# A change to a kernel

A Trainium2 kernel in raw Bass. Each change is traced through the code before it is run; then its result is given, and at the end why.

## The inputs

The reference program's inputs, by name, type and shape:

~~~text
r_dense_features: float32 [512, 128]
ids: int32 [512, 26]
tbl_0: float32 [1000, 128]
tbl_1: float32 [12500, 128]
tbl_2: float32 [1000, 128]
tbl_3: float32 [12500, 128]
tbl_4: float32 [1000, 128]
tbl_5: float32 [1250, 128]
tbl_6: float32 [12500, 128]
tbl_7: float32 [12500, 128]
tbl_8: float32 [125000, 128]
tbl_9: float32 [12500, 128]
tbl_10: float32 [12500, 128]
tbl_11: float32 [12500, 128]
tbl_12: float32 [1250, 128]
tbl_13: float32 [1000, 128]
tbl_14: float32 [1250, 128]
tbl_15: float32 [12500, 128]
tbl_16: float32 [1000, 128]
tbl_17: float32 [1000, 128]
tbl_18: float32 [12500, 128]
tbl_19: float32 [1250, 128]
tbl_20: float32 [1000, 128]
tbl_21: float32 [1000, 128]
tbl_22: float32 [1000, 128]
tbl_23: float32 [1000, 128]
tbl_24: float32 [1000, 128]
tbl_25: float32 [1000, 128]
W_top1: float32 [607, 512]
b_top1: float32 [512]
W_top2: float32 [512, 256]
b_top2: float32 [256]
W_top3: float32 [256, 1]
~~~

## The kernel

This version passes the check below.

~~~python
from contextlib import ExitStack
import concourse.bass as bass
from concourse import mybir
B = 512
D = 128
VOCAB = [1000, 12500, 1000, 12500, 1000, 1250, 12500, 12500, 125000, 12500, 12500, 12500, 1250, 1000,
         1250, 12500, 1000, 1000, 12500, 1250, 1000, 1000, 1000, 1000, 1000, 1000]
NT = len(VOCAB)
F = NT + 1
P = 128
T = B // P
QS = 32
SLOTS = P // 4
H1, H2 = 512, 256
N1, N2 = H1 // P, H2 // P
WARM = 4, 6
HOT_FROM = [0, 0, 0, 0, 0, 0, 0, 2, 2, 2]
HOT = len(HOT_FROM)
EARLY = HOT_FROM.count(0)
HOT_ROWS = min(VOCAB)
HR = 8
HP = HOT_ROWS // HR
HALVES = [slice(0, HR // 2), slice(HR // 2, HR)]
HA = HP // 16 * 16
STEPS = 3 * HR
RAWS = 3
LANDED = 32
SPREAD = [2, 4, 7, HOT]
HOT_TABLES = [i for i in range(NT) if VOCAB[i] == HOT_ROWS][:HOT]
TABLES = HOT_TABLES + [i for i in range(NT) if i not in HOT_TABLES]
FEATURES = [0] + [1 + i for i in TABLES]
FIRST_GATHERED = [sum(t >= start for start in HOT_FROM) for t in range(T)]
ROW0 = [sum(NT - FIRST_GATHERED[u] for u in range(t)) - FIRST_GATHERED[t] for t in range(T)]
ROWS = sum(NT - first for first in FIRST_GATHERED)
GROUPS = [[range(a, min(a + 4, NT)) for a in range(first, NT, 4)] for first in FIRST_GATHERED[:-1]]
HALF = SLOTS // 2
LAST = FIRST_GATHERED[-1]
DUOS = (NT - LAST) // 2
assert LAST + 2 * DUOS == NT
GROUPS.append([range(a, b) for a, b in ((0, 4), (4, DUOS), (DUOS, DUOS + 4), (DUOS + 4, 2 * DUOS - 1), (2 * DUOS - 1, 2 * DUOS))])
LAST_HALF_GROUPS = 2, 5
SHIFTS = (F - 1) // 2
ZROWS = F + SHIFTS
PAIRS = F * SHIFTS
PC = 3
KP = PAIRS // PC
PF = F // PC
GRAM_PARTS = 4
PART = SLOTS // GRAM_PARTS
WHOLE = [(0, F, 0), (F, ZROWS, 0)]
SECOND_END = 2 * PF + SHIFTS
PIECES = [(0, PF, 0), (PF + 1, F, PF + 1), (F, SECOND_END, 0), (SECOND_END, ZROWS, SECOND_END - F)]
PIECES_READ = [1, 3, 4]
KEEP_WARM = 20, 6, 2, 24
AFTER_HOT = [[], [("group", 0, 0)], [("group", 0, 1)], [("dense",)], [("group", 0, 2)], [("group", 0, 3), ("group", 0, 4)], []]
ITEMS = []
for _i in range(EARLY):
    ITEMS += [("hot", _i)] + AFTER_HOT[_i]
ITEMS += [("group", 1, 0), ("group", 1, 1), ("group", 1, 2), ("hot", 7), ("group", 1, 3), ("group", 1, 4)]
ITEMS += [("hot", 8), ("group", 2, 0), ("hot", 9)] + [("group", 2, g) for g in range(1, len(GROUPS[2]))]
ITEMS += [("group", 3, g) for g in range(len(GROUPS[3]))]
BANKS, _turned = [], 0
for _item in ITEMS:
    BANKS.append((2 + _item[1] % 2 if _item[1] <= EARLY else 2) if _item[0] == "hot" else _turned % 2)
    _turned += _item[0] != "hot"
BY_VECTOR = [("group", 3, 1), ("group", 3, 3)]
EYE, B1 = 0, P
PACKED = B1 + N1
def by_vector(item):
    return item in BY_VECTOR
def hot_columns(i):
    return slice(HOT_FROM[i] * P, B)
def copies(n, vector):
    return sum(by_vector(x) == vector for x in ITEMS[: n + 1])
def hot_done(i):
    return ITEMS.index(("hot", i)) + 1
def zs_done(t, c):
    if t < T - 1:
        return len(WHOLE) * (t + 1)
    return len(WHOLE) * t + PIECES_READ[c]
def of_last(n):
    half, duo = divmod(n, DUOS)
    return half, LAST + 2 * duo
def pair_rows():
    rows = []
    for f in range(F):
        for k in range(1, SHIFTS + 1):
            lo, hi = sorted((FEATURES[f], FEATURES[(f + k) % F]))
            rows.append(D + lo * F - lo * (lo + 1) // 2 + hi - lo - 1)
    return rows
def build(nc, dense, ids, cells, stack, hot_ids, hot_rows, tables, w1, w2, b2, w3, packed, out, ids_half):
    fp32, bf16, fp16, i32 = mybir.dt.float32, mybir.dt.bfloat16, mybir.dt.float16, mybir.dt.int32
    ALU = mybir.AluOpType
    ACT = mybir.ActivationFunctionType
    with ExitStack() as ctx:
        def sb(name, shape, dt=fp32):
            return ctx.enter_context(nc.sbuf_tensor(name, shape, dt))
        def pb(name, shape):
            return ctx.enter_context(nc.psum_tensor(name, shape, fp32))
        def sem(name):
            return ctx.enter_context(nc.semaphore(name))
        def top(x):
            return x.bitcast(bf16)[..., 1::2]
        idx = sb("idx", [P, T, NT], i32)
        cell = sb("cell", [P, 2, 2 * DUOS], i32)
        row = sb("row", [P, 2 * DUOS], i32)
        dense_rows = sb("dense_rows", [P, T, D])
        rows = sb("rows", [P, ROWS, D])
        xt = sb("xt", [D, T, P, F])
        xd = sb("xd", [D, T, P])
        small = sb("small", [P, PACKED])
        eye = small[:, EYE : EYE + P]
        b1s = small[:, B1 : B1 + N1]
        hot_row = sb("hot_row", [HP, HR])
        ids_first = sb("ids_first", [1, 2 * B], i32)
        ids16_first = sb("ids16_first", [1, 2 * B], fp16)
        ones16 = sb("ones16", [1, P], fp16)
        ids_rows = sb("ids_rows", [HOT - 2, B], i32)
        ids16 = sb("ids16", [HOT - 2, B], fp16)
        idb = sb("idb", [P, HOT, B], fp16)
        raw = [sb(f"raw{i}", [HP, HR, D]) for i in range(RAWS)]
        rest = [sb(f"rest{i}", [HP, HR, D]) for i in range(2)]
        low = [sb(f"low{i}", [HP, HR, D], bf16) for i in range(2)]
        onehot = [sb(f"onehot{i}", [HP, HR, B], bf16) for i in range(2)]
        idle = sb("idle", [P, 512], bf16)
        zs = sb("zs", [P, ZROWS * QS])
        flat = sb("flat", [P, PAIRS])
        pairs = sb("pairs", [KP, PC, P])
        w1s = sb("w1s", [P, 2 + PC, H1])
        w1d = sb("w1d", [P, H1])
        w2s = sb("w2s", [P, N1, H2])
        b2s = sb("b2s", [P, H2])
        w3s = sb("w3s", [P, H2])
        h1 = sb("h1", [P, N1, P])
        weighted = sb("weighted", [P, H2])
        ysq = sb("ysq", [P, T, QS])
        yt = sb("yt", [P, T, QS])
        p_tr = [pb(f"p_tr{i}", [P, 512]) for i in range(2)]
        p_gram = pb("p_gram", [P, SLOTS * QS])
        p_pair = pb("p_pair", [P, 512])
        p_hot = pb("p_hot", [P, 512])
        p_h1 = pb("p_h1", [P, 512])
        p_h2 = pb("p_h2", [P, 512])
        p_items = p_tr + [p_hot, p_h1]
        p_last_pairs = [p_pair, p_tr[0], p_tr[1]]
        s_ids = sem("s_ids")
        s_cell = sem("s_cell")
        s_row = sem("s_row")
        s_hot_row = sem("s_hot_row")
        s_ids_first = sem("s_ids_first")
        s_ids16_first = sem("s_ids16_first")
        s_ids_rows = sem("s_ids_rows")
        s_ids16 = sem("s_ids16")
        s_ids_half = sem("s_ids_half")
        s_idb = [sem(f"s_idb{i}") for i in range(len(SPREAD) - 1)]
        s_bcast = sem("s_bcast")
        s_idb_first = sem("s_idb_first")
        s_idb_second = sem("s_idb_second")
        s_dense = sem("s_dense")
        s_small = sem("s_small")
        s_w1d_in = sem("s_w1d_in")
        s_w1p = sem("s_w1p")
        s_w2 = sem("s_w2")
        s_w3 = sem("s_w3")
        s_b2 = sem("s_b2")
        s_bias = sem("s_bias")
        s_first_raw = [sem(f"s_first_raw{h}") for h in range(2)]
        s_raw = [sem(f"s_raw{i}") for i in range(RAWS)]
        s_rows = [[sem(f"s_rows{t}_{g}") for g in range(len(GROUPS[t]))] for t in range(T)]
        s_idle = sem("s_idle")
        s_clear = sem("s_clear")
        s_w1d = sem("s_w1d")
        s_rest = sem("s_rest")
        s_low = sem("s_low")
        s_onehot = sem("s_onehot")
        s_tr = sem("s_tr")
        s_act = sem("s_act")
        s_dve = sem("s_dve")
        s_gram = sem("s_gram")
        s_zs = sem("s_zs")
        s_flat = sem("s_flat")
        s_pt = sem("s_pt")
        s_pairs = sem("s_pairs")
        s_pairs_dve = sem("s_pairs_dve")
        s_l1 = sem("s_l1")
        s_h1 = sem("s_h1")
        s_h1_dve = sem("s_h1_dve")
        s_l2 = sem("s_l2")
        s_sum = sem("s_sum")
        s_y = sem("s_y")
        s_out = sem("s_out")
        block = ctx.enter_context(nc.Block())
        def raw_landed(i):
            return s_raw[i % RAWS], LANDED * (i // RAWS + (i % RAWS != 0))
        @block.sync
        def _(sp):
            def load_hot(i):
                table = tables[HOT_TABLES[i]].rearrange("(p k) d -> p k d", k=HR)
                for part in (slice(0, HA), slice(HA, HP)):
                    sp.dma_start(raw[i % RAWS][part, :, :], table[part, :, :]).then_inc(s_raw[i % RAWS], 16)
            def spread_ids(n):
                a, b = SPREAD[n : n + 2]
                rows_of = bass.AP(ids_half.tensor, ids_half.offset + (a - 2) * B, [[0, P], [B, b - a], [1, B]])
                sp.dma_start(idb[:, a:b, :], rows_of).then_inc(s_idb[n], 16)
            sp.dma_start(idx[:, :, :], ids.rearrange("(t p) f -> p t f", p=P)).then_inc(s_ids, 16)
            first = tables[HOT_TABLES[0]].rearrange("(p k) d -> p k d", k=HR)
            for h, half in enumerate(HALVES):
                for part in (slice(0, HA), slice(HA, HP)):
                    sp.dma_start(raw[0][part, half, :], first[part, half, :]).then_inc(s_first_raw[h], 16)
            sp.wait_ge(s_ids16, 1)
            sp.dma_start(ids_half, ids16[:, :]).then_inc(s_ids_half, 16)
            load_hot(1)
            sp.wait_ge(s_ids_half, 16)
            spread_ids(0)
            load_hot(2)
            sp.dma_start(cell[:, :, :], cells).then_inc(s_cell, 16)
            sp.dma_start(dense_rows[:, :, :], dense.rearrange("(t p) d -> p t d", p=P)).then_inc(s_dense, 16)
            spread_ids(1)
            w1_pairs = w1[2 * D :, :].rearrange("(c p) n -> p c n", p=KP)
            w2_rows = w2.rearrange("(k p) n -> p k n", p=P)
            for i in range(RAWS, HOT):
                sp.wait_ge(s_tr, hot_done(i - RAWS))
                load_hot(i)
                if i == RAWS:
                    sp.dma_start(w1s[:, 0:2, :], w1[0 : 2 * D, :].rearrange("(k p) n -> p k n", p=D)).then_inc(s_w1d_in, 16)
                    spread_ids(2)
                elif i <= RAWS + PC:
                    c = i - RAWS - 1
                    sp.dma_start(w1s[0:KP, 2 + c, :], w1_pairs[:, c, :]).then_inc(s_w1p, 16)
                elif i == RAWS + PC + 1:
                    sp.dma_start(w2s[:, :, :], w2_rows).then_inc(s_w2, 16)
            for t in range(T):
                sp.wait_ge(s_y, t + 1)
                sp.dma_start(out[t * P : (t + 1) * P, :].rearrange("(q s) o -> q (s o)", s=QS), yt[0:P:QS, t, :]).then_inc(s_out, 16)
            sp.wait_ge(s_out, 16 * T)
        @block.gpsimd
        def _(pool):
            pool.wait_ge(s_ids, 16)
            for t in range(T - 1):
                for g, group in enumerate(GROUPS[t]):
                    for j in group:
                        pool.indirect_dma_start(
                            rows[:, ROW0[t] + j, :], None, tables[TABLES[j]],
                            bass.IndirectOffsetOnAxis(ap=idx[:, t, j : j + 1], axis=0),
                        ).then_inc(s_rows[t][g], 16)
            pool.wait_ge(s_row, 1)
            for g, group in enumerate(GROUPS[T - 1]):
                for n in group:
                    pool.indirect_dma_start(
                        rows[:, ROW0[T - 1] + LAST + n, :], None, stack,
                        bass.IndirectOffsetOnAxis(ap=row[:, n : n + 1], axis=0),
                    ).then_inc(s_rows[T - 1][g], 16)
        def copy_out(copy, n):
            kind, *which = ITEMS[n]
            bank = p_items[BANKS[n]]
            if kind == "group":
                t, g = which
                if t == T - 1:
                    half, f = of_last(GROUPS[t][g][0])
                    size = 2 * len(GROUPS[t][g])
                    dst = xt[:, t, :, 1 + f : 1 + f + size].rearrange("d (q s) f -> d f q s", s=SLOTS)
                    src = bank[:, 0 : size * P // 2].rearrange("d (f q s) -> d f q s", f=size, s=HALF)
                    return copy(dst[:, :, :, half * HALF : (half + 1) * HALF], src)
                size, f = len(GROUPS[t][g]), 1 + GROUPS[t][g][0]
                dst = xt[:, t, :, f : f + size].rearrange("d b f -> d f b")
                return copy(dst, bank[:, 0 : size * P].rearrange("d (f b) -> d f b", f=size))
            f, t0 = (1 + which[0], HOT_FROM[which[0]]) if which else (0, 0)
            return copy(xt[:, t0:, :, f], bank[:, t0 * P :].rearrange("d (t b) -> d t b", b=P))
        @block.scalar
        def _(act):
            act.dma_start(ids_first[:, :], hot_ids[0:2, :].rearrange("(o a) b -> o (a b)", o=1)).then_inc(s_ids_first, 16)
            act.dma_start(hot_row[:, :], hot_rows).then_inc(s_hot_row, 16)
            act.dma_start(ids_rows[:, :], hot_ids[2:, :]).then_inc(s_ids_rows, 16)
            act.dma_start(small[:, :], packed).then_inc(s_small, 16)
            act.dma_start(b2s[:, :], b2.to_broadcast([P, H2])).then_inc(s_b2, 16)
            act.dma_start(w3s[:, :], w3.to_broadcast([P, H2])).then_inc(s_w3, 16)
            act.wait_ge(s_bcast, 2)
            nc.scalar.copy(idb[0:HP, 1, :], p_tr[1][0:HP, :]).then_inc(s_idb_second, 1)
            def copy_here(*item):
                n = ITEMS.index(item)
                act.wait_ge(s_tr, n + 1)
                if item == ("dense",):
                    nc.scalar.copy(xd[:, :, :], p_items[BANKS[n]][:, :].rearrange("d (t b) -> d t b", b=P))
                copy_out(nc.scalar.copy, n).then_inc(s_act, 1)
            def pick(t, c, end):
                z = zs[:, :]
                shift = 1 if t == T - 1 and c == 0 else QS
                z = bass.AP(z.tensor, z.offset + shift + c * PF * (QS + 1), [z.ap[0], [QS + 1, (end - c) * PF], [shift, SHIFTS]])
                act.wait_ge(s_zs, zs_done(t, end - 1))
                if t:
                    act.wait_ge(s_pt, t)
                once = flat[:, c * KP : end * KP].rearrange("p (f k) -> p f k", k=SHIFTS)
                nc.scalar.copy(once, z).then_inc(s_flat, 1)
            def pairs_out(t):
                act.wait_ge(s_pt, t + 1)
                if t:
                    act.wait_ge(s_l1, t)
                for a, b in ((0, 1), (1, PC)):
                    turned = p_pair[0:KP, a * P : b * P].rearrange("p (c b) -> p c b", b=P)
                    nc.scalar.copy(pairs[:, a:b, :], turned).then_inc(s_pairs, 1)
            def relu(t, outputs):
                act.wait_ge(s_l1, t + 1)
                if t:
                    act.wait_ge(s_l2, t)
                for n in outputs:
                    nc.scalar.activation(h1[:, n, :], p_h1[:, n * P : (n + 1) * P], ACT.Relu,
                                         bias=b1s[:, n : n + 1]).then_inc(s_h1, 1)
            for i in range(EARLY):
                copy_here("hot", i)
                for item in AFTER_HOT[i]:
                    copy_here(*item)
            act.wait_ge(s_small, 16)
            copy_here("group", 1, 0)
            copy_here("group", 1, 1)
            copy_here("group", 1, 2)
            copy_here("hot", 7)
            copy_here("group", 1, 3)
            pick(0, 0, PC)
            copy_here("group", 1, 4)
            pairs_out(0)
            copy_here("hot", 8)
            relu(0, range(N1))
            copy_here("group", 2, 0)
            pick(1, 0, PC)
            pairs_out(1)
            copy_here("hot", 9)
            copy_here("group", 2, 1)
            copy_here("group", 2, 2)
            copy_here("group", 2, 3)
            relu(1, range(N1))
            copy_here("group", 3, 0)
            pick(2, 0, PC)
            pairs_out(2)
            relu(2, range(N1))
            copy_here("group", 3, 2)
            copy_here("group", 3, 4)
            def last_pairs_out(c):
                act.wait_ge(s_pt, T + c)
                nc.scalar.copy(pairs[:, c, :], p_last_pairs[c][0:KP, 0:P]).then_inc(s_pairs, 1)
            pick(T - 1, 0, 1)
            act.wait_ge(s_l1, T - 1)
            last_pairs_out(0)
            pick(T - 1, 1, 2)
            pick(T - 1, 2, 3)
            last_pairs_out(2)
            relu(T - 1, range(N1 // 2))
        @block.vector
        def _(dve):
            nc.vector.memset(idle[:, :], 0.0).then_inc(s_idle, 1)
            nc.vector.memset(ones16[:, :], 1.0)
            dve.wait_ge(s_ids_first, 16)
            nc.vector.tensor_copy(ids16_first[:, :], ids_first[:, :]).then_inc(s_ids16_first, 1)
            dve.wait_ge(s_ids_rows, 16)
            nc.vector.tensor_copy(ids16[:, :], ids_rows[:, :]).then_inc(s_ids16, 1)
            nc.vector.memset(ysq[:, :, :], 0.0)
            dve.wait_ge(s_bcast, 1)
            nc.vector.tensor_copy(idb[0:HP, 0, :], p_tr[0][0:HP, :]).then_inc(s_idb_first, 1)
            dve.wait_ge(s_hot_row, 16)
            def compare(i):
                if i == 0:
                    dve.wait_ge(s_idb_first, 1)
                elif i == 1:
                    dve.wait_ge(s_idb_second, 1)
                else:
                    dve.wait_ge(s_idb[sum(i >= start for start in SPREAD) - 1], 16)
                if i >= 2:
                    dve.wait_ge(s_tr, hot_done(i - 2))
                cols = hot_columns(i)
                for k in range(HR):
                    nc.vector.tensor_scalar(onehot[i % 2][:, k, cols], idb[0:HP, i, cols], hot_row[:, k : k + 1], None,
                                            ALU.is_equal).then_inc(s_onehot, 1)
            def split(i):
                if i:
                    dve.wait_ge(*raw_landed(i))
                for h, half in enumerate(HALVES):
                    if i == 0:
                        dve.wait_ge(s_first_raw[h], LANDED)
                    words = raw[i % RAWS][:, half, :]
                    nc.vector.tensor_sub(rest[i % 2][:, half, :], words, top(words)).then_inc(s_rest, 1)
                for h, half in enumerate(HALVES):
                    dve.wait_ge(s_rest, 2 * i + h + 1)
                    words = rest[i % 2][:, half, :]
                    nc.vector.tensor_sub(low[i % 2][:, half, :], words, top(words)).then_inc(s_low, 1)
            def mixed(i):
                parts = raw[i % RAWS], rest[i % 2], low[i % 2]
                dve.wait_ge(s_idb[sum(i >= start for start in SPREAD) - 1], 16)
                dve.wait_ge(s_tr, hot_done(i - 2))
                cols = hot_columns(i)
                for n in range(4):
                    for k in (2 * n, 2 * n + 1):
                        nc.vector.tensor_scalar(onehot[i % 2][:, k, cols], idb[0:HP, i, cols], hot_row[:, k : k + 1], None,
                                                ALU.is_equal).then_inc(s_onehot, 1)
                    level, h = divmod(n, 2)
                    if n == 0:
                        dve.wait_ge(*raw_landed(i))
                    if level:
                        dve.wait_ge(s_rest, 2 * i + h + 1)
                    words = parts[level][:, HALVES[h], :]
                    nc.vector.tensor_sub(parts[level + 1][:, HALVES[h], :], words, top(words)).then_inc(
                        s_low if level else s_rest, 1)
            def turn_gram(t):
                z = zs[:, :].rearrange("p (g f) -> p g f", f=QS)
                gram = p_gram[:, :].rearrange("p (s g) -> p g s", g=QS)
                dve.wait_ge(s_gram, t + 1)
                if t:
                    dve.wait_ge(s_flat, t)
                for a, b, g in WHOLE if t < T - 1 else PIECES:
                    nc.vector.transpose(z[:, a:b, :], gram[:, g : g + b - a, :]).then_inc(s_zs, 1)
            def copy_here(*item):
                n = ITEMS.index(item)
                dve.wait_ge(s_tr, n + 1)
                copy_out(nc.vector.tensor_copy, n).then_inc(s_dve, 1)
            def bias(t):
                nc.vector.tensor_copy(p_h2[:, 0:H2], b2s[:, :]).then_inc(s_bias, 1)
            def results_out(t):
                if t == 0:
                    dve.wait_ge(s_w3, 16)
                dve.wait_ge(s_l2, t + 1)
                nc.vector.scalar_tensor_tensor(weighted[:, :], p_h2[:, 0:H2], 0.0, w3s[:, :], ALU.max, ALU.mult,
                                               accum_out=ysq[:, t, 0:1]).then_inc(s_sum, 1)
                dve.wait_ge(s_sum, t + 1)
                if t < T - 1:
                    bias(t + 1)
                nc.vector.transpose(yt[:, t, :], ysq[:, t, :]).then_inc(s_y, 1)
            for i in range(HOT - 1):
                if i == 4:
                    nc.vector.memset(p_gram[:, :], 0.0).then_inc(s_clear, 1)
                if i == 6:
                    dve.wait_ge(s_w1d_in, 16)
                    nc.vector.tensor_add(w1d[:, :], w1s[:, 0, :], w1s[:, 1, :]).then_inc(s_w1d, 1)
                if i < EARLY:
                    compare(i)
                    split(i)
                else:
                    mixed(i)
            dve.wait_ge(s_cell, 16)
            nc.vector.tensor_add(row[:, :], cell[:, 0, :], cell[:, 1, :]).then_inc(s_row, 1)
            dve.wait_ge(s_b2, 16)
            bias(0)
            turn_gram(0)
            mixed(9)
            turn_gram(1)
            results_out(0)
            turn_gram(2)
            results_out(1)
            copy_here("group", 3, 1)
            results_out(2)
            copy_here("group", 3, 3)
            turn_gram(3)
            dve.wait_ge(s_pt, T + 1)
            dve.wait_ge(s_l1, T - 1)
            nc.vector.tensor_copy(pairs[:, 1, :], p_last_pairs[1][0:KP, 0:P]).then_inc(s_pairs_dve, 1)
            dve.wait_ge(s_l1, T + 1)
            dve.wait_ge(s_l2, T - 1)
            for n in range(N1 // 2, N1):
                nc.vector.tensor_scalar(h1[:, n, :], p_hot[:, (n - 2) * P : (n - 1) * P], b1s[:, n : n + 1], 0.0,
                                        ALU.add, ALU.max).then_inc(s_h1_dve, 1)
            results_out(T - 1)
        @block.tensor
        def _(pe):
            order = []
            def through(last, *item):
                order.append(item)
                assert ITEMS[len(order) - 1] == item
                last.then_inc(s_tr, 1)
            def bank_free(n):
                if BANKS[n] in BANKS[:n]:
                    last = max(m for m in range(n) if BANKS[m] == BANKS[n])
                    vector = by_vector(ITEMS[last])
                    pe.wait_ge(s_dve if vector else s_act, copies(last, vector))
            def features_copied(t, groups):
                n = max(n for n, x in enumerate(ITEMS) if x[0] == "group" and x[1] == t and x[2] < groups
                        or x[0] == "hot" and HOT_FROM[x[1]] <= t)
                pe.wait_ge(s_act, copies(n, False))
                if copies(n, True):
                    pe.wait_ge(s_dve, copies(n, True))
            def select(i, a=0, b=STEPS):
                n = ITEMS.index(("hot", i))
                cols = hot_columns(i)
                if a == 0:
                    bank_free(n)
                    if i:
                        pe.wait_ge(*raw_landed(i))
                for step in range(a, b):
                    j, k = divmod(step, HR)
                    h = k // (HR // 2)
                    if j == 0 and i < EARLY:
                        pe.wait_ge(s_onehot, HR * i + k + 1)
                    elif step == 0:
                        pe.wait_ge(s_onehot, HR * (i + 1))
                    if k % (HR // 2) == 0:
                        if j == 0 and i == 0:
                            pe.wait_ge(s_first_raw[h], LANDED)
                        elif j == 1:
                            pe.wait_ge(s_rest, 2 * i + h + 1)
                        elif j == 2:
                            pe.wait_ge(s_low, 2 * i + h + 1)
                    part = top(raw[i % RAWS][:, k, :]) if j == 0 else top(rest[i % 2][:, k, :]) if j == 1 else low[i % 2][:, k, :]
                    last = nc.tensor.matmul(p_items[BANKS[n]][:, cols], part, onehot[i % 2][:, k, cols],
                                            start=step == 0, stop=step == STEPS - 1)
                if b == STEPS:
                    through(last, "hot", i)
            def turn_dense():
                n = ITEMS.index(("dense",))
                bank_free(n)
                pe.wait_ge(s_dense, 16)
                for t in range(T):
                    last = nc.tensor.transpose(p_items[BANKS[n]][:, t * P : (t + 1) * P], dense_rows[:, t, :], eye)
                through(last, "dense")
            def turn_group(t, g):
                n = ITEMS.index(("group", t, g))
                if (t, g) == (0, 0):
                    pe.wait_ge(s_idb_first, 1)
                elif (t, g) == (0, 1):
                    pe.wait_ge(s_idb_second, 1)
                bank_free(n)
                pe.wait_ge(s_rows[t][g], 16 * len(GROUPS[t][g]))
                for m, j in enumerate(GROUPS[t][g]):
                    last = nc.tensor.transpose(p_items[BANKS[n]][:, m * P : (m + 1) * P], rows[:, ROW0[t] + j + (LAST if t == T - 1 else 0), :], eye)
                through(last, "group", t, g)
            def gram(t, part):
                if t == T - 1:
                    if part % (GRAM_PARTS // 2) == 0:
                        features_copied(t, LAST_HALF_GROUPS[part // (GRAM_PARTS // 2)])
                elif part == 0:
                    features_copied(t, len(GROUPS[t]))
                if part == 0:
                    if t:
                        pe.wait_ge(s_zs, zs_done(t - 1, PC - 1))
                    else:
                        pe.wait_ge(s_clear, 1)
                for s in range(part * PART, (part + 1) * PART):
                    for q in range(4):
                        x = xt[:, t, q * SLOTS + s, :]
                        last = nc.tensor.matmul(p_gram[q * QS : q * QS + F, s * QS : s * QS + F], x, x, start=True, stop=True)
                if part == GRAM_PARTS - 1:
                    last.then_inc(s_gram, 1)
            def layer1_bank(t, n):
                if t == T - 1 and n >= N1 // 2:
                    return p_hot[:, (n - 2) * P : (n - 1) * P]
                return p_h1[:, n * P : (n + 1) * P]
            def layer1_dense(t, outputs=range(N1)):
                for n in outputs:
                    if n == 0:
                        if t:
                            pe.wait_ge(s_h1, N1 * t)
                        else:
                            pe.wait_ge(s_w1d, 1)
                            pe.wait_ge(s_act, copies(ITEMS.index(("hot", EARLY)), False))
                    nc.tensor.matmul(layer1_bank(t, n), w1d[:, n * P : (n + 1) * P], xd[:, t, :],
                                     start=n == 0 or t == T - 1 and n == N1 // 2, stop=False, skip_group_check=True)
            def turn_pairs(t, c, bank):
                pe.wait_ge(s_flat, t + (c + 1 if t == T - 1 else 1))
                return nc.tensor.transpose(bank, flat[:, c * KP : (c + 1) * KP], eye)
            def turn_all_pairs(t):
                if t:
                    pe.wait_ge(s_pairs, 2 * t)
                for c in range(PC):
                    last = turn_pairs(t, c, p_pair[0:KP, c * P : (c + 1) * P])
                last.then_inc(s_pt, 1)
            def layer1(t, n, c):
                return nc.tensor.matmul(layer1_bank(t, n), w1s[0:KP, 2 + c, n * P : (n + 1) * P], pairs[:, c, :],
                                        start=False, stop=c == PC - 1, skip_group_check=True)
            def layer1_first(t):
                if t == 0:
                    pe.wait_ge(s_w1p, 16 * PC)
                pe.wait_ge(s_pairs, 2 * t + 1)
                for n in range(N1):
                    layer1(t, n, 0)
            def layer1_others(t):
                pe.wait_ge(s_pairs, 2 * t + 2)
                for n in range(N1):
                    for c in range(1, PC):
                        last = layer1(t, n, c)
                last.then_inc(s_l1, 1)
            def layer2(t, k):
                if k == 0:
                    if t == 0:
                        pe.wait_ge(s_w2, 16)
                    pe.wait_ge(s_bias, t + 1)
                if t == T - 1 and k >= N1 // 2:
                    pe.wait_ge(s_h1_dve, k - 1)
                else:
                    pe.wait_ge(s_h1, N1 * t + k + 1)
                last = nc.tensor.matmul(p_h2[:, 0:H2], h1[:, k, :], w2s[:, k, :], start=False, stop=k == N1 - 1, skip_group_check=True)
                if k == N1 - 1:
                    last.then_inc(s_l2, 1)
            def keep_warm(bank, count, columns=512):
                for _ in range(count):
                    nc.tensor.matmul(bank[:, 0:columns], idle[:, 0:P], idle[:, 0:columns], start=True, stop=True)
            pe.wait_ge(s_idle, 1)
            keep_warm(p_h1, WARM[0])
            pe.wait_ge(s_ids16_first, 1)
            for n in range(2):
                nc.tensor.matmul(p_tr[n][0:HP, :], ones16[:, 0:HP], ids16_first[:, n * B : (n + 1) * B],
                                 start=True, stop=True).then_inc(s_bcast, 1)
            keep_warm(p_h1, WARM[1] - 1)
            keep_warm(p_h2, 1)
            for i in range(EARLY):
                select(i)
                if i == 0:
                    pe.wait_ge(s_small, 16)
                for kind, *which in AFTER_HOT[i]:
                    if kind == "dense":
                        turn_dense()
                    else:
                        turn_group(*which)
            select(7, 0, HR)
            for part in range(GRAM_PARTS):
                gram(0, part)
                select(7, HR + 4 * part, HR + 4 * part + 4)
                if part < 3:
                    turn_group(1, part)
            turn_group(1, 3)
            select(8, 0, 2 * HR)
            layer1_dense(0)
            turn_group(1, 4)
            turn_all_pairs(0)
            select(8, 2 * HR)
            layer1_first(0)
            gram(1, 0)
            layer1_others(0)
            gram(1, 1)
            select(9, 0, HR)
            layer2(0, 0)
            layer2(0, 1)
            gram(1, 2)
            turn_group(2, 0)
            gram(1, 3)
            layer2(0, 2)
            layer2(0, 3)
            layer1_dense(1)
            select(9, HR, 2 * HR)
            turn_all_pairs(1)
            select(9, 2 * HR)
            turn_group(2, 1)
            layer1_first(1)
            turn_group(2, 2)
            turn_group(2, 3)
            layer1_others(1)
            gram(2, 0)
            layer2(1, 0)
            layer2(1, 1)
            gram(2, 1)
            turn_group(3, 0)
            layer2(1, 2)
            gram(2, 2)
            layer2(1, 3)
            gram(2, 3)
            layer1_dense(2)
            turn_group(3, 1)
            keep_warm(p_hot, KEEP_WARM[0], P)
            turn_all_pairs(2)
            keep_warm(p_hot, KEEP_WARM[1], P)
            layer1_first(2)
            gram(3, 0)
            layer1_others(2)
            gram(3, 1)
            for k in range(N1):
                layer2(2, k)
            turn_group(3, 2)
            keep_warm(p_hot, KEEP_WARM[3], P)
            turn_group(3, 3)
            layer1_dense(T - 1)
            turn_group(3, 4)
            for part in range(GRAM_PARTS // 2, GRAM_PARTS):
                gram(T - 1, part)
            keep_warm(p_tr[1], KEEP_WARM[2])
            pe.wait_ge(s_pairs, 2 * (T - 1))
            turn_pairs(T - 1, 0, p_last_pairs[0][0:KP, 0:P]).then_inc(s_pt, 1)
            pe.wait_ge(s_pairs, 2 * T - 1)
            layer1(T - 1, 0, 0)
            turn_pairs(T - 1, 1, p_last_pairs[1][0:KP, 0:P]).then_inc(s_pt, 1)
            layer1(T - 1, 1, 0)
            turn_pairs(T - 1, 2, p_last_pairs[2][0:KP, 0:P]).then_inc(s_pt, 1)
            layer1(T - 1, 2, 0)
            layer1(T - 1, 3, 0)
            pe.wait_ge(s_pairs_dve, 1)
            for n in range(N1):
                layer1(T - 1, n, 1)
            pe.wait_ge(s_pairs, 2 * T)
            for n in range(N1):
                last = layer1(T - 1, n, 2)
                if n % 2:
                    last.then_inc(s_l1, 1)
            for k in range(N1):
                layer2(T - 1, k)
def kernel(**inputs):
    import numpy as np
    import concourse.bacc as bacc
    from concourse.bass_utils import run_bass_kernel_spmd as run
    nc = bacc.Bacc("TRN2", target_bir_lowering=False, num_devices=1)
    arrays = {}
    def given(name, a):
        a = np.ascontiguousarray(a)
        arrays[name] = a
        return nc.dram_tensor(name, a.shape, mybir.dt.from_np(a.dtype), kind="ExternalInput").ap()
    w1 = np.asarray(inputs["W_top1"])
    order = list(range(D)) + list(range(w1.shape[0] - D, w1.shape[0])) + pair_rows()
    ids = np.asarray(inputs["ids"])
    base = dict(zip(TABLES[LAST:], np.cumsum([0] + [VOCAB[i] for i in TABLES[LAST:]])))
    slots = np.arange(P).reshape(4, 2, HALF).transpose(1, 0, 2).reshape(2, P // 2)
    cells = np.zeros((P, 2, 2 * DUOS), np.int32)
    for n in range(2 * DUOS):
        half, j = of_last(n)
        for side in range(2):
            table = TABLES[j + side]
            cells[side * P // 2 : (side + 1) * P // 2, 0, n] = ids[(T - 1) * P + slots[half], table]
            cells[side * P // 2 : (side + 1) * P // 2, 1, n] = base[table]
    stack = given("stack", np.concatenate([np.asarray(inputs[f"tbl_{i}"]) for i in TABLES[LAST:]]))
    tables = [given(f"table{i}", inputs[f"tbl_{i}"]) for i in range(NT)]
    rows = np.arange(HOT_ROWS, dtype=np.float32).reshape(HP, HR)
    packed = np.concatenate([np.eye(P, dtype=np.float32), np.asarray(inputs["b_top1"]).reshape(N1, P).T], axis=1)
    args = [
        given("dense", inputs["r_dense_features"]),
        given("ids_", ids[:, TABLES]),
        given("cells", cells),
        stack,
        given("hot_ids", ids[:, HOT_TABLES].T),
        given("hot_rows", rows),
        tables,
        given("w1", w1[order]),
        given("w2", inputs["W_top2"]),
        given("b2", np.asarray(inputs["b_top2"]).reshape(1, H2)),
        given("w3", np.asarray(inputs["W_top3"]).reshape(1, H2)),
        given("packed", packed),
        nc.dram_tensor("out", (B, 1), mybir.dt.float32, kind="ExternalOutput").ap(),
        nc.dram_tensor("ids_half", (HOT - 2, B), mybir.dt.float16).ap(),
    ]
    build(nc, *args)
    return run(nc, [arrays], core_ids=[0]).results[0]["out"]
~~~

## The check

Each version is built for the chip and then run in the instruction-level simulator with its race detector on. The run must end, and the outputs must be finite and agree with the reference within bounds. A version can fail by a data race, a semaphore race, a deadlock, NaN or inf, wrong values, a read of memory that it has not written, or a refusal by the build. The simulator fills memory that was never written with NaN and refuses most reads of bytes that still belong to an earlier tile.

## Change 1, to the kernel above

~~~diff
--- before.py
+++ after.py
@@ -51,7 +51,7 @@
 SECOND_END = 2 * PF + SHIFTS
 PIECES = [(0, PF, 0), (PF + 1, F, PF + 1), (F, SECOND_END, 0), (SECOND_END, ZROWS, SECOND_END - F)]
 PIECES_READ = [1, 3, 4]
-KEEP_WARM = 20, 6, 2, 24
+KEEP_WARM = 20, 25
 AFTER_HOT = [[], [("group", 0, 0)], [("group", 0, 1)], [("dense",)], [("group", 0, 2)], [("group", 0, 3), ("group", 0, 4)], []]
 ITEMS = []
 for _i in range(EARLY):
@@ -386,18 +386,19 @@
                 dve.wait_ge(s_idb[sum(i >= start for start in SPREAD) - 1], 16)
                 dve.wait_ge(s_tr, hot_done(i - 2))
                 cols = hot_columns(i)
-                for n in range(4):
-                    for k in (2 * n, 2 * n + 1):
-                        nc.vector.tensor_scalar(onehot[i % 2][:, k, cols], idb[0:HP, i, cols], hot_row[:, k : k + 1], None,
-                                                ALU.is_equal).then_inc(s_onehot, 1)
-                    level, h = divmod(n, 2)
-                    if n == 0:
+                for k in range(HR):
+                    nc.vector.tensor_scalar(onehot[i % 2][:, k, cols], idb[0:HP, i, cols], hot_row[:, k : k + 1], None,
+                                            ALU.is_equal).then_inc(s_onehot, 1)
+                    level, quarter = divmod(k, 4)
+                    part = slice(2 * quarter, 2 * quarter + 2)
+                    if k == 0:
                         dve.wait_ge(*raw_landed(i))
                     if level:
-                        dve.wait_ge(s_rest, 2 * i + h + 1)
-                    words = parts[level][:, HALVES[h], :]
-                    nc.vector.tensor_sub(parts[level + 1][:, HALVES[h], :], words, top(words)).then_inc(
-                        s_low if level else s_rest, 1)
+                        dve.wait_ge(s_rest, 2 * i + quarter // 2 + 1)
+                    words = parts[level][:, part, :]
+                    last = nc.vector.tensor_sub(parts[level + 1][:, part, :], words, top(words))
+                    if quarter % 2:
+                        last.then_inc(s_low if level else s_rest, 1)
             def turn_gram(t):
                 z = zs[:, :].rearrange("p (g f) -> p g f", f=QS)
                 gram = p_gram[:, :].rearrange("p (s g) -> p g s", g=QS)
@@ -636,6 +637,7 @@
             turn_group(2, 1)
             layer1_first(1)
             turn_group(2, 2)
+            keep_warm(p_hot, KEEP_WARM[1], P)
             turn_group(2, 3)
             layer1_others(1)
             gram(2, 0)
@@ -651,21 +653,19 @@
             turn_group(3, 1)
             keep_warm(p_hot, KEEP_WARM[0], P)
             turn_all_pairs(2)
-            keep_warm(p_hot, KEEP_WARM[1], P)
             layer1_first(2)
             gram(3, 0)
             layer1_others(2)
             gram(3, 1)
-            for k in range(N1):
+            turn_group(3, 2)
+            for k in range(N1 - 1):
                 layer2(2, k)
-            turn_group(3, 2)
-            keep_warm(p_hot, KEEP_WARM[3], P)
             turn_group(3, 3)
-            layer1_dense(T - 1)
             turn_group(3, 4)
+            layer2(2, N1 - 1)
             for part in range(GRAM_PARTS // 2, GRAM_PARTS):
                 gram(T - 1, part)
-            keep_warm(p_tr[1], KEEP_WARM[2])
+            layer1_dense(T - 1)
             pe.wait_ge(s_pairs, 2 * (T - 1))
             turn_pairs(T - 1, 0, p_last_pairs[0][0:KP, 0:P]).then_inc(s_pt, 1)
             pe.wait_ge(s_pairs, 2 * T - 1)
~~~

### Trace

1. The diff, hunk by hunk.
 - `KEEP_WARM` shrinks from four entries to `20, 25`.
 - `mixed` (hot tables 7, 8, 9) interleaves one compare with one two-row `tensor_sub`. It touches `onehot`, `rest`, `low`, `raw`, `s_onehot`, `s_rest`, `s_low`.
 - `keep_warm(p_hot, KEEP_WARM[1], P)` is added between `turn_group(2, 2)` and `turn_group(2, 3)`. It makes 25 matmuls into `p_hot[:, 0:128]`.
 - The tail drops three `keep_warm` calls, moves `turn_group(3, 2)` ahead of `layer2(2, ...)`, moves `layer2(2, 3)` behind `turn_group(3, 4)`, and moves `layer1_dense(T - 1)` behind `gram(3, 3)`.

2. `KEEP_WARM`: the remaining uses are indices 0 and 1 only; uses of 2 and 3 are removed. No index error.

3. `mixed`, by k, for i = 7.
 - k=0: compare column 0, wait for raw, write `rest[1]` rows 0:2, no increment.
 - k=1: rows 2:4, `s_rest` goes 14 to 15.
 - k=2: rows 4:6, none. k=3: rows 6:8, `s_rest` = 16.
 - k=4: waits `2*7+0+1` = 15 and writes `low` rows 0:2. k=5: the same wait, `s_low` = 15.
 - k=6: waits 16. k=7: `s_low` = 16.
 Each half still gives one increment, so the tensor engine's waits `2 * i + h + 1` mean the same halves.

4. Does the unsignalled even quarter leave a hole? The odd quarter follows on the vector engine, whose queue the Trainium skill calls strict FIFO. Its DRAIN section says the next op does not start until the pipe is empty, barring an unheld op. The same page warns that this drain is no fence for a same-engine read-after-write. The read of an even quarter, though, comes behind a semaphore wait on the odd quarter's later completion, with another op between. The first version leans on the same shape: `memset(ones16)` has no increment and is covered by `s_ids16_first`. Overwrites of `rest[i % 2]` and `low[i % 2]` still come after `dve.wait_ge(s_tr, hot_done(i - 2))`. `s_onehot` still gains 8 per table. This hunk closes.

5. The added `keep_warm(p_hot, 25, P)`: who last used `p_hot`? The item numbers are: 18 group(1,4), 19 hot 8, 20 group(2,0), 21 hot 9, 22 group(2,1), 23 group(2,2), 24 group(2,3), 25 to 29 group(3,0..4). `BANKS` gives hot 8 and hot 9 bank 2, which is `p_hot`, because 8 and 9 exceed `EARLY` = 7. Hot 9 has `hot_columns` 256:512. It is read out by the scalar engine in `copy_here("hot", 9)`, from `bank[:, t0 * P :]`, also columns 256:512.

6. Is that copy ordered before the new matmuls? The tensor engine's waits after `select(9, 2 * HR)` are these.
 - `turn_group(2, 1)`: bank 0, last user item 18, `s_act` >= 19.
 - `layer1_first(1)`: `s_pairs` >= 3.
 - `turn_group(2, 2)`: bank 1, last user item 20, `s_act` >= 21, which covers items 0 to 20.
 - `s_rows` waits, which come from DMA.
 On the scalar engine the order is `copy_here("group", 2, 0)`, `pick(1, 0, PC)`, `pairs_out(1)`, `copy_here("hot", 9)`. `s_pairs` = 3 is the first increment of `pairs_out(1)`, earlier than the hot 9 copy. Hot 9 is item 21, the 22nd scalar copy. No wait up to this point requires `s_act` >= 22.

7. Is the ordering supplied by a neighbour? `turn_group(2, 3)` is item 24 in bank 0. Its last user is item 22, so it waits `s_act` >= 23, which does cover hot 9, but it stands after the added line. `gram(2, 0)` also covers it, later still. The earlier version's first late `keep_warm(p_hot, ...)` stood behind that `gram`. So the matmuls and the scalar read of `p_hot` are unordered.

8. Do they touch the same memory? The bytes differ: the matmuls write columns 0:128, the copy reads 256:512. The bank is the same, and 128 output partitions span every quadrant. The Trainium skill's PSUM page says a TensorE write and a ScalarE read in one bank × quadrant collide even at disjoint columns, raise `PSUM_COLLISION`, and can corrupt the read. After `s_pairs` = 3 the scalar engine still has the second pairs copy and then the hot 9 copy; the tensor engine has four layer-1 matmuls and four transposes. Overlap is plausible, and nothing excludes it.

9. Are unordered same-bank accesses perhaps ordinary in this kernel? The late paths keep engines in separate banks: `p_last_pairs` uses three, `layer1_bank` sends the last outputs to `p_hot` while `relu` reads `p_h1`, and `bank_free` guards whole banks. The new line is the exception.

10. Tail, deadlock question. `turn_group(3, 2)` needs the copy of item 25 by the scalar engine, which waits only on earlier work. `turn_group(3, 3)` needs `s_dve` >= 1, from `copy_here("group", 3, 1)`, which comes before `results_out(2)`. `turn_group(3, 4)` needs item 27 copied, after `relu(2)`, fed by `layer1_others(2)`. `layer2(2, 3)` then raises `s_l2` to 3, freeing `results_out(2)` and the second vector copy that `gram(3, 2)` awaits. No cycle; the `through` assertions see 27, 28, 29 in order.

11. `layer1_dense(T - 1)` after the grams: it waits `s_h1` >= 12, so `relu(2)` has read `p_h1`. `n == 0` clears the `p_h1` bits and `n == 2` the `p_hot` bits, before any `layer1(3, ...)`. The dropped `keep_warm(p_tr[1])` carried no wait, and `features_copied(3, 5)` already covers both `p_tr` banks. This is sound.

12. Weighing: the tail and `mixed` hold. The one fault is the `p_hot` bank, written by the tensor engine with no order against the scalar copy of hot 9. The forecast is a PSUM bank conflict reported as a data race. The doubt is that the bytes themselves are disjoint, so a detector that compared only bytes, or only actual overlap in time, could miss it.

Verdict before the run: it fails with a data race (chance of passing: 23 in 100).

### Result

The version failed with a data race.

~~~text
PsumBankConflict: PSUM bank conflict (core 0): Activation READ(p_hot) and the earlier PE WRITE(p_hot) both use PSUM bank 5, partitions 0-31, and nothing orders them: the earlier instruction is PE instruction #600 and engine Activation is only synchronized with PE instructions through #584.
Prior Instruction I-1468 :  PE Matmult out=[dt.float32@p_hot_set:[[512, 128], [1, 128]]] in=[dt.bfloat16@idle_set:[[512, 128], [1, 128]], dt.bfloat16@idle_set:[[512, 128], [1, 128]]] start_tensor_calc=True stop_tensor_calc=True tile_size=(128, 128) tile_position=(0, 0) 
Current Instruction I-390 : ACT TensorCopy wait:S[s_tr]>=22 out=[dt.float32@xt_set+6922:[[13824, 128], [27, 256]]] in=[dt.float32@p_hot_set+256:[[512, 128], [1, 256]]]  update:S[s_act]++1
~~~

## Trying a fix

Step 7 found it: I-390, waiting `S[s_tr]>=22`, is the hot 9 copy reading `p_hot` from column 256; PE #600 (I-1468) belongs to the added `keep_warm`. The repair can supply `s_act >= 22` before those matmuls; later `p_hot` writes already follow larger `s_act` waits.

~~~diff
--- before.py
+++ after.py
@@ -638,4 +638,5 @@
             layer1_first(1)
             turn_group(2, 2)
+            pe.wait_ge(s_act, copies(ITEMS.index(("hot", 9)), False))
             keep_warm(p_hot, KEEP_WARM[1], P)
             turn_group(2, 3)
~~~

The count is 22, so all 25 matmuls follow the hot 9 read. That copy needs only `select(9, 2 * HR)` and earlier tensor work, all issued before the wait, so no cycle forms; `turn_group(2, 3)` waits for 23 anyway. Increment 23 follows 22 on the scalar engine. The remaining risk is a hidden fault in the reordered tail, whose bank waits and accumulation starts hold when recounted. Chance of passing: 90 in 100.

The patched version passed the check.

The patched version passes, which confirms the ordering; it was not run on a chip. The wait cures the fault with no surplus order, keeps every line of the change, and gives up the warm-up's overlap with the hot 9 copy and with the scalar work queued ahead of it. Moving the `keep_warm` call behind `turn_group(2, 3)`, which waits for `s_act` >= 23, would also order the two; that was not run. The forecast's "needs only" is too narrow: the scalar queue first passes `pick(1, 0, PC)`, which awaits the vector engine's `s_zs` from `turn_gram(1)`. That waits on `gram(1, 3)` and follows `mixed(9)`, and neither needs tensor work behind the added wait, so still no cycle forms.

## Why change 1 failed

The rule is on the Trainium skill's PSUM page: two engines may not use one bank × quadrant together, disjoint columns included. In the kernel before the change the `p_hot` warm-ups follow `gram(2, 0)`, whose `features_copied` waits for `s_act` >= 25. The fault is real on a chip: an overlap in time raises `PSUM_COLLISION` and can give wrong values in the read.

The trace in hindsight. The forecast before the first run was right, by the real cause. Steps 5 to 8 decided it, and they hold when recounted. The result settles the doubt in step 12: the detector flags the bank although the columns differ, and goes by missing order. The patched version keeps the `mixed` and tail edits and passes, which supports steps 4, 10 and 11 in the simulator.

To carry over. When a matmul, a warm-up included, is added or moved, find the other engines' accesses to the same PSUM bank and quadrants, and check that waits, direct or through other engines, put each of them wholly before or wholly after it, even if the columns are disjoint.
